# A change to a kernel

A Trainium2 kernel in Tile. Each change is traced through the code before it is run; then its result is given, and at the end why.

## The inputs

From the reference program:

~~~python
kernel_name = 'mk_conv_preact_d4_conv_nchw128_3db239'
~~~

The reference program's inputs, by name, type and shape:

~~~text
x: float32 [4, 128, 128, 128]
L0_conv_offset_w: float32 [27, 128, 3, 3]
L0_conv_offset_b: float32 [27]
L0_conv_weight: float32 [128, 128, 3, 3]
L1_conv_w3: float32 [16, 128, 5, 7]
L1_conv_w4: float32 [16, 16]
L1_conv_w5: float32 [128, 16]
L2_conv_pre_w: float32 [128]
L2_conv_pre_b: float32 [128]
L2_conv_post_w: float32 [128]
L2_conv_post_b: float32 [128]
L2_conv_dw_w: float32 [64, 1, 3, 3]
L2_conv_in_proj_w: float32 [256, 64]
L2_conv_conv_w: float32 [128, 1, 3, 3]
L2_conv_conv_b: float32 [128]
L2_conv_x_proj_w: float32 [4, 36, 128]
L2_conv_dt_w: float32 [4, 128, 4]
L2_conv_dt_b: float32 [4, 128]
L2_conv_A_logs: float32 [512, 16]
L2_conv_Ds: float32 [512]
L2_conv_out_norm_w: float32 [128]
L2_conv_out_norm_b: float32 [128]
L2_conv_out_proj_w: float32 [64, 128]
L3_conv_W: float32 [128, 128, 3, 3]
L3_conv_b: float32 [128]
~~~

## The kernel

This version passes the check below. Parts that the changes do not touch are left out, as marked.

~~~python
from contextlib import ExitStack
import numpy as np
import concourse.bass as bass
import concourse.tile as tile
from concourse import mybir
from concourse.masks import make_identity
from concourse._compat import with_exitstack
F32 = mybir.dt.float32
I32 = mybir.dt.int32
U32 = mybir.dt.uint32
AF = mybir.ActivationFunctionType
ALU = mybir.AluOpType
PSUM = bass.MemoryType.PSUM
DRAM = bass.MemoryType.DRAM
P = 128
H = 128
W = 128
HW = H * W
R = 4
N = R * W
NBLK = H // R
KK = 9
NST = 16
NDIR = 4
DTR = 4
HALF = P // 2
Q = 32
NG = 4
GN_EPS = 1e-5
PRE_EPS = 1e-6
OUT_EPS = 1e-5
MAX_OFF = max(H, W) / 4.0
THETA = 0.7
LATE = 10
RUSH = 2.0
TW = W + 1
ROWS = 16
BPS = ROWS // R
SB = 8
BPB = SB // R
LOG_EXP = "natural_log_exp_and_others"
V_PREW, V_PREB, V_POSTW, V_POSTB, V_CONVB, V_ONW, V_ONB, V_B3 = range(8)
V_DTB = 8
V_DS = 12
NVEC = 16
def taps():
    order = [4] + [t for t in range(9) if t != 4]
    return [(t, t // 3 - 1, t % 3 - 1) for t in order]
def span(shift, n):
    lo, hi = max(0, -shift), n - max(0, shift)
    return slice(lo, hi), slice(lo + shift, hi + shift)
def row_span(y0, shift, top, rows=R):
    lo, hi = max(0, -(y0 + shift)), min(rows, H - (y0 + shift))
    if lo >= hi:
        return None
    return slice(lo, hi), slice(y0 + lo + shift - top, y0 + hi + shift - top)
def keep_order(tc, started):
    last = {}
    for ins in tc.nc.cur_bb.bb.instructions[started:]:
        before = last.get(ins.engine)
        if before is not None:
            tc.add_manual_dep(
                ins,
                before,
                mybir.DependencyInfo(mybir.DependencyClass.NoSync, mybir.DependencyReason.DATA),
                reason="in order",
            )
        last[ins.engine] = ins.name
MORE = None
# ... lines 70 to 86 left out
def conv_preact_kernel(ctx: ExitStack, tc: tile.TileContext, a: dict, nb: int):
    nc = tc.nc
    x_in, out = a["x"], a["out"]
    const = ctx.enter_context(tc.tile_pool(name="const", bufs=1))
    small = ctx.enter_context(tc.tile_pool(name="small", bufs=2))
    dram = ctx.enter_context(tc.tile_pool(name="dram", bufs=2, space=DRAM))
    pss = ctx.enter_context(tc.tile_pool(name="scps", bufs=1, space=PSUM))
    psb = ctx.enter_context(tc.tile_pool(name="bgps", bufs=1, space=PSUM))
    def load(pool, src, shape, name, **kw):
        t = pool.tile(shape, F32, name=name, **kw)
        nc.sync.dma_start(t, src)
        return t
    def bank(which, name):
        return psb.tile([P, N], F32, name=name, tag=f"bank{which}")
    waiting = []
    beside = {}
    def store(dst, src, after=3, of=None):
        waiting.append([after, of, dst, src])
    def stored(of):
        return all(w[1] is not of for w in waiting)
    def tick():
        for w in waiting:
            w[0] -= 1
        due = [w for w in waiting if w[0] <= 0]
        waiting[:] = [w for w in waiting if w[0] > 0]
        for w in due:
            nc.sync.dma_start(*w[2:])
    def flush():
        while waiting:
            nc.sync.dma_start(*waiting.pop(0)[2:])
    ident = const.tile([P, P], F32, name="ident")
    make_identity(nc, ident)
    less = const.tile([P, P], F32, name="less")
# ... lines 120 to 129 left out
    def col(i):
        return vec[:, i : i + 1]
    def eps_col(value, name):
        t = const.tile([P, 1], F32, name=name)
        nc.vector.memset(t, value)
        return t
# ... lines 136 to 139 left out
    zero = const.tile([P, 2 * P], F32, name="zero")
    nc.vector.memset(zero, 0.0)
    wd = const.tile([P, NDIR, P], F32, name="wd")
    with ExitStack() as s:
        temp = s.enter_context(tc.tile_pool(name="temp", bufs=1))
# ... lines 145 to 153 left out
    ds = const.tile([P, 1], F32, name="ds")
    nc.vector.reduce_sum(ds, vec[:, V_DS : V_DS + NDIR], axis=mybir.AxisListType.X)
    def slots(n):
        for _ in range(n):
            yield None
    def blk(t, i):
        return t[:, i * N : (i + 1) * N]
    def rows_of(t, y, n):
        return t[:, y * W : (y + n) * W].rearrange("p (r w) -> p r w", w=W)
    def flat(t):
        return t.rearrange("p r w -> p (r w)")
    def rsqrt(dst, src, eps):
        nc.scalar.activation(dst, src, AF.Ln, bias=eps)
        nc.scalar.activation(dst, dst, AF.Exp, scale=-0.5)
    def gn_affine(stats, which=0):
        both = bank(which, "pmv")
        mv = small.tile([P, 2], F32, name="mv")
# ... lines 171 to 175 left out
        d = small.tile([P, 1], F32, name="gnd")
        nc.vector.tensor_sub(d, mv[:, 0:1], pm)
        e = small.tile([P, 1], F32, name="gne")
# ... lines 179 to 183 left out
        sc = small.tile([P, 1], F32, name="gnscale")
        rsqrt(sc, pv, gn_eps)
        yield None
        sh = small.tile([P, 1], F32, name="gnshift")
# ... lines 188 to 190 left out
    def new_stats(b, layer):
        return small.tile([P, NBLK, 6], F32, name=f"stats_{b}_{layer}", tag="stats", bufs=3)
    def image(name, parts=P):
        return dram.tile([parts, HW], F32, name=name)
    def layer0_table(st, spare=True):
        xb = x_in[st["b"]].rearrange("c h w -> c (h w)")
        stats = new_stats(st["b"], 0)
        table = dram.tile([TW * TW, 4 * P], F32, name="table")
# ... lines 199 to 201 left out
        with ExitStack() as s:
            lp = s.enter_context(tc.tile_pool(name="l0l", bufs=2, side="right"))
            got = {}
            def fetch(j):
                got[j] = load(lp, xb[:, 2 * j * N : 2 * (j + 1) * N], [P, 2 * N], "xst", bufs=3)
            def measure(j):
                for i in range(2):
                    nc.vector.bn_stats(stats[:, 2 * j + i, :], blk(got[j], i))
# ... lines 210 to 220 left out
            def fetch_block(i):
                got["x", i] = load(lp, blk(xb, i), [P, N], "xt", bufs=4)
            def normalise(i):
                got["n", i] = xn = lp.tile([P, N], F32, name="xn", bufs=3)
                nc.scalar.activation(xn, got["x", i], AF.Identity, bias=sh, scale=sc)
                store(blk(xnd, i), xn)
            def turn(i):
                got["t", i] = pt = bank(2, "pt") if spare else pss.tile([P, N], F32, name="pt", tag="pa", bufs=2)
                for r in range(R):
                    nc.tensor.transpose(
                        pt[:, r * P : (r + 1) * P], got["n", i][:, r * W : (r + 1) * W], ident
                    )
            def put(i):
                y = i * R
                gt = lp.tile([P, R, P], F32, name="gt", bufs=4)
                nc.scalar.copy(gt, got["t", i])
                for q in range(4):
                    ty, tx = y + 1 - q // 2, 1 - q % 2
                    store(
                        tv[ty : ty + R, tx : tx + W, q, :].rearrange("y x c -> x y c"), gt
                    )
                st["rows"] = i + 1
            for f in weave(NBLK, [[(4, put)], [(0, fetch_block), (2, normalise)], [(3, turn)]]):
                yield 0.25 + 0.75 * f
            flush()
        st["rows"] = NBLK + 1
    def layer0(st, pairs=10):
        while "table" not in st:
            yield None
        xb = x_in[st["b"]].rearrange("c h w -> c (h w)")
        table, xnd = st["table"], st["xn"]
        keep, stats_out = image("x1d"), new_stats(st["b"], 1)
        with ExitStack() as s:
            wp = s.enter_context(tc.tile_pool(name="l0w", bufs=1))
            ow = load(wp, a["ow"], [P, KK, Q], "ow_sb")
            ob = load(wp, a["ob"].partition_broadcast(P), [P, Q], "ob_sb")
            w0 = load(wp, a["w0"], [P, KK, P], "w0_sb")
            gp = s.enter_context(tc.tile_pool(name="l0g", bufs=pairs))
            pp = s.enter_context(tc.tile_pool(name="l0p", bufs=2))
            mp = s.enter_context(tc.tile_pool(name="l0m", bufs=1))
            got = {}
            def fetch_strip(j):
                y0 = j * ROWS
                top, end = max(0, y0 - 1), min(H, y0 + ROWS + 1)
                xs = pp.tile([P, ROWS + 2, W], F32, name="xs", bufs=1)
                nc.sync.dma_start(xs[:, 0 : end - top, :], rows_of(xnd, top, end - top))
                base = load(pp, a["base"][j], [P, 2, ROWS, KK], "base")
                got["s", j] = xs, base, top
            def positions(j):
                y0 = j * ROWS
                xs, base, top = got["s", j]
                got["third"] = True
                po = bank(3, "po")
                po3 = po.rearrange("p (r w) -> p r w", w=W)
                jobs = [[] for _ in range(BPS)]
                for t, ty, tx in taps():
                    for q in range(BPS):
                        rs = row_span(y0 + q * R, ty, top)
                        if rs is not None:
                            (ro, rf), (co, cf) = rs, span(tx, W)
                            jobs[q].append((po3[q * Q : (q + 1) * Q, ro, co], ow[:, t, :], xs[:, rf, cf]))
                for n in range(KK):
                    for q in range(BPS):
                        if n < len(jobs[q]):
                            dst, wt, src = jobs[q][n]
                            nc.tensor.matmul(dst, wt, src, start=n == 0, stop=n == len(jobs[q]) - 1)
                    yield
                pos_c = mp.tile([P, N], F32, name="pos_c")
                nc.scalar.copy(pos_c, po)
                yield
                pt = bank(3, "ptp")
                for r in range(R):
                    nc.tensor.transpose(pt[:, r * P : (r + 1) * P], pos_c[:, r * W : (r + 1) * W], ident)
                yield
                off = mp.tile([P, ROWS, Q], F32, name="off")
                nc.vector.tensor_tensor(
                    off,
                    pt.rearrange("p (n c) -> p n c", c=Q),
                    ob.unsqueeze(1).to_broadcast([P, ROWS, Q]),
                    ALU.add,
                )
                got["third"] = False
                mask = mp.tile([P, ROWS, KK], F32, name="mask")
                nc.scalar.activation(mask, off[:, :, 18:27], AF.Exp, scale=-1.0)
                yield
                shape = [P, 2, ROWS * KK]
                pos = mp.tile([P, 2, ROWS, KK], F32, name="pos")
                nc.vector.tensor_scalar(
# ... lines 309 to 314 left out
                whole = mp.tile(shape, I32, name="whole")
                nc.vector.tensor_copy(whole, pos)
                yield
                wts = mp.tile([P, 2, 2, ROWS * KK], F32, name="wts")
# ... lines 319 to 321 left out
                low = mp.tile(shape, F32, name="low")
                nc.vector.tensor_tensor(low, whole, far, ALU.subtract)
                yield
                held = mp.tile(shape, F32, name="held")
# ... lines 326 to 341 left out
                idx = pp.tile([P, ROWS * KK], U32, name="idx")
# ... lines 343 to 345 left out
                wt = pp.tile(shape, F32, name="wt")
                nc.vector.tensor_mul(wt, wts[:, 0:1, 0].to_broadcast(shape), wts[:, :, 1])
                got["i", j] = wt.rearrange("p q (r b k) -> p r b k q", r=R, b=BPS), idx
                got["l", j] = wts
            def lower_weights(j):
                wts = got.pop(("l", j))
                wl = bank(2, "wl")[:, 0 : 2 * ROWS * KK]
                nc.vector.tensor_mul(
                    wl.rearrange("p (q n) -> p q n", q=2),
                    wts[:, 1:2, 0].to_broadcast([P, 2, ROWS * KK]), wts[:, :, 1],
                )
                got["p"] = wl.rearrange("p (q r b k) -> p r b k q", q=2, r=R, b=BPS)
            def where(n):
                i, k = divmod(n, KK)
                return i, k, i // BPS, i % BPS
            def gather(n):
# ... lines 362 to 365 left out
                for h in range(2):
                    got["g", n, h] = g = gp.tile([P, 2, 4, P], F32, name="g")
                    for r in range(2):
                        m = ((2 * h + r) * BPS + q) * KK + k
                        nc.gpsimd.indirect_dma_start(
                            out=g[:, r].rearrange("p q c -> p (q c)"),
                            out_offset=None,
                            in_=table,
                            in_offset=bass.IndirectOffsetOnAxis(ap=idx[:, m : m + 1], axis=0),
                        )
                    if h == 1 and n >= 2:
                        g, w = neighbour(n - 2, h, 1, 1)
                        nc.gpsimd.tensor_scalar(g, g, w, None, ALU.mult)
            def neighbour(n, h, r, c):
                i, k, j, q = where(n)
                return got["g", n, h][:, r, c, :], got["i", j][0][:, 2 * h + r, q, k, c : c + 1]
            def weigh_upper(h):
                def one(n):
                    for r in range(2):
                        for c in range(2):
                            if h == 1 and r == 1 and c == 1 and n + 2 < NBLK * KK:
                                continue
                            g, w = neighbour(n, h, r, c)
                            nc.scalar.activation(g, g, AF.Copy, scale=w)
                return one
            def weigh_lower(h):
                def one(n):
                    i, k, j, q = where(n)
                    if h == 0 and n % (BPS * KK) == 0:
                        lower_weights(j)
                    g = got["g", n, h][:, :, 2:4, :]
                    wl = got["p"][:, 2 * h : 2 * h + 2, q, k, :]
                    nc.vector.tensor_mul(g, g, wl.unsqueeze(3).to_broadcast([P, 2, 2, P]))
                return one
            def turn(n):
                at = got["at"] = 1 if got.get("third") or got.get("at") == 3 else 3
                got["t", n] = pst = bank(at, "pst")
                for r in range(R):
                    g = got["g", n, r // 2]
                    for q in range(4):
                        nc.tensor.matmul(
                            pst[:, r * P : (r + 1) * P], g[:, r % 2, q, :], ident,
                            start=q == 0, stop=q == 3, is_transpose=True,
                        )
                for h in range(2):
                    del got["g", n, h]
            def copy(late):
                def one(n):
                    if ("t", n) not in got or not late and not (got["at"] == 1 and got.get("third")):
                        return
                    got["c", n] = smp = pp.tile([P, N], F32, name="smp")
                    nc.scalar.copy(smp, got.pop(("t", n)))
                return one
            def project(n):
                i, k, j, q = where(n)
                if k == 0:
                    got["a", i] = bank(0, "acc")
                nc.tensor.matmul(got["a", i], w0[:, k, :], got.pop(("c", n)), start=k == 0, stop=k == KK - 1)
            def add(n):
                i, k, j, q = where(n)
                if k < KK - 1:
                    return
                x1 = pp.tile([P, N], F32, name="x1")
                nc.vector.tensor_add(x1, got.pop(("a", i)), got.pop(("x", i)))
                nc.vector.bn_stats(stats_out[:, i, :], x1)
                store(blk(keep, i), x1)
            per, strips = BPS * KK, H // ROWS
            ahead = {}
            def look(n):
                j, m = divmod(n, per)
                if m == 0 and j + 1 < strips:
                    fetch_strip(j + 1)
                    ahead[j + 1] = positions(j + 1)
                if m > 1:
                    next(ahead.get(j + 1, iter(())), None)
                if m == per - 1:
                    for _ in ahead.get(j + 1, ()):
                        pass
            share = 0.02
            while st["rows"] < ROWS // R + 2:
                yield None
            flush()
            beside["full"] = True
            while beside.get("own") or beside.get("third"):
                yield None
            fetch_strip(0)
            for n, _ in enumerate(positions(0)):
                yield share * min(1.0, (n + 1) / 21)
            order = [[(2, weigh_upper(0)), (2, weigh_lower(0)), (3, turn), (5, project)], [(6, add), (0, gather), (4, copy(True))],
                     [(2, weigh_upper(1)), (2, weigh_lower(1))], [(0, look), (3, copy(False))], []]
            while st["rows"] <= NBLK:
                yield None
            for f in weave(NBLK * KK, order):
                yield share + (1.0 - share) * f
            flush()
            beside["full"] = False
        st["x1"], st["stats1"] = keep, stats_out
    def layer1(st):
        M = 7 * 16
        x1d, stats = st["x1"], st["stats1"]
        keep, stats_out = image("x2d"), new_stats(st["b"], 2)
        with ExitStack() as s:
            wp = s.enter_context(tc.tile_pool(name="l1w", bufs=1))
            pp = s.enter_context(tc.tile_pool(name="l1p", bufs=2))
# ... lines 470 to 472 left out
            yield from slots(3)
            pw = bank(0, "pw")
            nc.tensor.matmul(pw[0:M, 0:P], w4, w5, start=True, stop=True)
            w54 = wp.tile([M, P], F32, name="w54")
            yield None
            nc.scalar.copy(w54, pw[0:M, 0:P])
            yield None
            moved = []
            for n in range(2):
                t = wp.tile([M, SB, W], F32, name=f"moved{n}")
                nc.gpsimd.memset(t, 0.0)
                moved.append(t)
            sc, sh = yield from gn_affine(stats)
            got = {}
            def strip(i):
                y0 = i // BPB * SB
                return max(0, y0 - 4), min(H, y0 + SB + 4)
            def fetch(i):
                if i % BPB == 0:
                    top, end = strip(i)
                    got["x", i // BPB] = xr = pp.tile([P, SB + 8, W], F32, name="xr")
                    nc.sync.dma_start(xr[:, 0 : end - top, :], rows_of(x1d, top, end - top))
            def normalise(i):
                j = i // BPB
                top, end = strip(i)
                if i % BPB == 0:
                    got["n", j] = pp.tile([P, SB + 8, W], F32, name="xn1", bufs=3)
                half = (end - top + 1) // 2
                o = slice(0, half) if i % BPB == 0 else slice(half, end - top)
                for y in range(o.start, o.stop, R):
                    sl = slice(y, min(y + R, o.stop))
                    nc.scalar.activation(
                        got["n", j][:, sl, :], got["x", j][:, sl, :], AF.Identity, bias=sh, scale=sc
                    )
            def rows_in(i):
                xn, top = got["n", i // BPB], strip(i)[0]
                got["p", i] = p1 = bank(i % 2 * 2, "p1")[0:M].rearrange("p (r w) -> p r w", w=W)
                use = [(ky, row_span(i * R, 2 * ky - 4, top)) for ky in (2, 0, 1, 3, 4)]
                use = [x for x in use if x[1] is not None]
                for n, (ky, (o, f)) in enumerate(use):
                    nc.tensor.matmul(
                        p1[:, o, :], w3[:, ky, :], xn[:, f, :], start=n == 0, stop=n == len(use) - 1
                    )
                    yield
            def copy(i):
                j, q = divmod(i, BPB)
                if q == 0:
                    got["t", j] = pp.tile([M, SB, W], F32, name="t")
                nc.scalar.copy(got["t", j][:, q * R : (q + 1) * R, :], got.pop(("p", i)))
            def move(i):
                j, q = divmod(i, BPB)
                if q == BPB - 1:
                    for kx in range(7):
                        o, f = span(3 * kx - 9, W)
                        part = slice(kx * 16, (kx + 1) * 16)
                        store(moved[j % 2][part, :, o], got["t", j][part, :, f])
            def fetch_block(i):
                got["r", i] = load(pp, blk(x1d, i), [P, N], "xr1", bufs=4)
            def columns_in(i):
                j, q = divmod(i, BPB)
                got["q", i] = p2 = bank(1, "p2")
                nc.tensor.matmul(
                    p2, w54, flat(moved[j % 2][:, q * R : (q + 1) * R, :]), start=True, stop=True
                )
            def add(i):
                x2 = pp.tile([P, N], F32, name="x2")
                nc.vector.tensor_add(x2, got.pop(("q", i)), got.pop(("r", i)))
                nc.vector.bn_stats(stats_out[:, i, :], x2)
                store(blk(keep, i), x2)
# ... lines 542 to 546 left out
    def layer2_pre(st):
        CH = 32
# ... lines 549 to 551 left out
        nd = dram.tile([P, (H + 2) * W], F32, name="nd")
        st["z"], st["y1"], st["u"], st["out"] = zd, yd, (urow, ucol), 0
        low = slice(0, HALF)
        with ExitStack() as s:
            wp = s.enter_context(tc.tile_pool(name="l2w", bufs=1))
            pp = s.enter_context(tc.tile_pool(name="l2p", bufs=2))
# ... lines 558 to 560 left out
            convw = wp.tile([P, 6, P], F32, name="convw_sb")
# ... lines 562 to 565 left out
            diag = wp.tile([P, 3, P], F32, name="diag")
# ... lines 567 to 575 left out
            cms = wp.tile([P, P], F32, name="cms")
# ... lines 577 to 580 left out
            shc = wp.tile([P, 1], F32, name="shc")
# ... lines 582 to 584 left out
            def fetch(i):
                got["x", i] = load(pp, blk(x2d, i), [P, N], "xr2", bufs=3)
            def centre(i):
                got["d", i] = pd = bank(2, "pd2")
                nc.tensor.matmul(pd, cms, got.pop(("x", i)), start=True, stop=True)
            def square(i):
                pd = got.pop(("d", i))
                got["d", i] = d = pp.tile([P, N], F32, name="d2", bufs=3)
                nc.scalar.activation(d, pd, AF.Identity, bias=shc)
                got["s", i] = sq = pp.tile([P, N], F32, name="sq2", bufs=3)
                nc.scalar.activation(sq, pd, AF.Square, bias=shc)
            def spread_variance(i):
                got["v", i] = pv = bank(2, "pv2")
                nc.tensor.matmul(pv, jmat, got["s", i], start=True, stop=True)
            def invert(i):
                rsqrt(got["s", i], got.pop(("v", i)), pre_eps)
            def scale(i):
                d = got["d", i]
                nc.gpsimd.tensor_mul(d, d, got.pop(("s", i)))
            def affine(i):
                d = got.pop(("d", i))
                nc.scalar.activation(d, d, AF.Identity, bias=col(V_PREB), scale=col(V_PREW))
                store(nd[:, (i * R + 1) * W : ((i + 1) * R + 1) * W], d, 1, nd)
            def windows(i):
                if not stored(nd):
                    flush()
                got["w", i] = a, b = [pp.tile([P, R + 1, W], F32, name=f"win{h}", bufs=3) for h in range(2)]
                for t, of, own in ((a, slice(HALF, P), slice(HALF, P)), (b, low, low)):
                    other = low if t is a else slice(HALF, P)
                    nc.sync.dma_start(t[own], rows_of(nd[of], i * R + 1, R + 1))
                    nc.sync.dma_start(t[other], rows_of(nd[of], i * R, R + 1))
# ... lines 616 to 631 left out
            def copy(i):
                j, q = divmod(i, BPB)
                if q == 0:
                    got["us", j] = pp.tile([P, SB, W], F32, name="u2")
                    got["zs", j] = pp.tile([P, SB, W], F32, name="z2")
                sl = slice(q * R, (q + 1) * R)
                nc.scalar.activation(
                    flat(got["us", j][:, sl, :]), got.pop(("u", i)), AF.Identity, bias=col(V_CONVB)
                )
                yt = pp.tile([P, N], F32, name="yt")
                nc.scalar.copy(yt, got.pop(("y", i)))
                store(blk(yd, i)[low], yt[low])
                out = W if i == 0 else 0
                store(yd[HALF:P, i * N - W + out : (i + 1) * N - W], yt[HALF:P, out:])
            def gate(i):
                got["z", i] = pz = bank(2, "pz")
                nc.tensor.matmul(pz, inz, flat(got.pop(("w", i))[0][:, 0:R, :]), start=True, stop=True)
            def finish_strip(i):
# ... lines 650 to 669 left out
                if y0 % CH == 0:
                    got["c"] = pp.tile([P, W, CH], F32, name="cols", bufs=1)
# ... lines 672 to 688 left out
    def scan(pull):
        hp = ctx.enter_context(tc.tile_pool(name="sch", bufs=5, side="right"))
        bp = ctx.enter_context(tc.tile_pool(name="scb", bufs=2, side="right"))
        sp = ctx.enter_context(tc.tile_pool(name="scp", bufs=2, side="right"))
        seq = []
        for st in sts:
            for k in (0, 1, 3, 2):
                back = k >= 2
                order = reversed(range(NBLK)) if back else range(NBLK)
                seq += [(st, k, i, back) for i in order]
        carries = {}
        blocks = [{} for _ in seq] + [None]
        ahead = {"turn": -1, "made": 0}
        def decays(at):
            beside["decays"] = lambda: decays(at + 1)
            while ahead["made"] < min(at + 2, len(seq) * NST):
                decay(ahead["made"])
                ahead["made"] += 1
        def fetch(t):
            if t < len(seq):
                st, k, i, _ = seq[t]
                while st.get("out", 0) < (i + 1 if k == 0 else NBLK + 1):
                    pull()
                    tick()
                if "y" not in st:
                    st["y"] = image("yrow"), image("ycol")
                    st["bc"] = [dram.tile([NBLK, 2, 2, NST, N], F32, name=f"bcd{o}") for o in range(2)]
                us = st["u"]
                if not stored(us[0]):
                    flush()
                blocks[t]["u"] = load(sp, blk(us[k % 2], i), [P, N], "u", bufs=4)
        def prepare(t, early=False):
            st, k, i, back = seq[t]
            c = blocks[t]
            if (st["b"], k) not in carries:
                carries[st["b"], k] = carry = small.tile([P, NST], F32, name="carry")
                nc.vector.memset(carry, 0.0)
            c["carry"] = carries[st["b"], k]
            c["bc"] = st["bc"][k % 2][i, k // 2]
            u = c["u"]
            own = beside.get("own")
            beside["prepares"] = own
            def place(name):
                return bank(3, name) if own else pss.tile([P, N], F32, name=name, tag="dub")
            yield None
            if own:
                yield None
            pdt = place("pdt")
            nc.tensor.matmul(pdt, wd[:, k, :], u, start=True, stop=True)
            yield None
            dtb = col(V_DTB + k)
            e = sp.tile([P, N], F32, name="e", bufs=1)
            nc.scalar.activation(e, pdt, AF.Abs, bias=dtb)
            above = sp.tile([P, N], F32, name="above", bufs=1)
            nc.scalar.activation(above, pdt, AF.Relu, bias=dtb)
            yield None
            nc.scalar.activation(e, e, AF.Exp, scale=-1.0)
            yield None
            one_e = sp.tile([P, N], F32, name="one_e", bufs=1)
            nc.scalar.activation(one_e, e, AF.Identity, bias=1.0)
            yield None
            if not back:
                px = place("pxbc")
                nc.tensor.matmul(px, xbc[:, k, :], u, start=True, stop=True)
            ln = sp.tile([P, N], F32, name="ln", bufs=1)
            nc.scalar.activation(ln, one_e, AF.Ln)
            yield None
            if not back:
                bc = sp.tile([4 * NST, N], F32, name="bc", bufs=1)
                nc.scalar.copy(bc, px[0 : 4 * NST])
                store(st["bc"][k][i].rearrange("d j s t -> (d j s) t"), bc)
            nc.scalar.activation(one_e, one_e, AF.Identity, bias=minus)
            yield from slots(1 if own else 2 if early else 4)
            pd = place("psum")
            for n, (t, sign) in enumerate(((e, ident), (one_e, less), (ln, ident), (above, ident))):
                nc.tensor.matmul(pd, sign, t, start=n == 0, stop=n == 3)
            yield from slots(1 if early else 2)
            steps = sp.tile([P, 2, N], F32, name="steps", bufs=1)
            delta, du = steps[:, 0, :], steps[:, 1, :]
            nc.scalar.copy(delta, pd)
            beside["prepares"] = False
            yield from slots(2 if early else 1)
            nc.gpsimd.tensor_mul(du, delta, u)
            c["steps"] = sd = dram.tile([P, 2 * N], F32, name="stepsd", bufs=4)
            store(sd, steps.rearrange("p j t -> p (j t)"), 2)
        def spread_steps(t, g):
            blocks[t]["d", g] = p = sp.tile([P, N], F32, name="delta", bufs=6)
            src = blocks[t]["steps"][g * Q : (g + 1) * Q, 0:N]
            nc.sync.dma_start(p, src.unsqueeze(1).to_broadcast([Q, P // Q, N]))
        def spread_products(t):
            blocks[t]["du"] = p = sp.tile([P, NG, N], F32, name="du", bufs=1)
            for g in range(NG):
                src = blocks[t]["steps"][g * Q : (g + 1) * Q, N : 2 * N]
                nc.sync.dma_start(p[:, g, :], src.unsqueeze(1).to_broadcast([Q, P // Q, N]))
        def states_up(t, j):
            c = blocks[t]
            c["pb", j] = p = pss.tile([P, N], F32, name="dub", tag="dub")
            nc.tensor.matmul(p, xb[:, seq[t][1], j, :], c["u"], start=True, stop=True)
        def inputs(t, j, engine):
            c = blocks[t]
            c["h", j] = h = hp.tile([P, NG, N], F32, name="h")
            b = c["pb", j] if engine is nc.vector else c["bb"]
            engine.tensor_mul(h, c["du"], b.unsqueeze(1).to_broadcast([P, NG, N]))
        def spread_inputs(t):
            blocks[t]["bb"] = p = bp.tile([P, N], F32, name="bb", bufs=1)
            src = blocks[t]["bc"][0].rearrange("(s n) t -> s n t", n=NG)[:, NG - 1, :]
            nc.sync.dma_start(p, src.unsqueeze(0).to_broadcast([Q, P // Q, N]))
        def spread_outputs(t):
            blocks[t]["cb"] = p = bp.tile([P, NG, N], F32, name="cb")
            src = blocks[t]["bc"][1].rearrange("(s n) t -> s (n t)", n=NG)
            nc.sync.dma_start(
                p.rearrange("p n t -> p (n t)"), src.unsqueeze(0).to_broadcast([Q, P // Q, NG * N])
            )
        def decay(n):
            t, n = divmod(n, NST)
            j, g = divmod(n, NG)
            k = seq[t][1]
            turn = (ahead["turn"] + 1) % 3
            if turn == 2 and (not beside.get("own") or beside.get("prepares")):
                turn = 0
            ahead["turn"] = turn
            if turn == 2:
                beside["third"] = beside.get("third", 0) + 1
                blocks[t]["third", n] = True
            pa = bank(3, "pa3") if turn == 2 else pss.tile([P, N], F32, name="pa", bufs=2)
            at = g * NG + j
            nc.scalar.activation(pa, blocks[t]["d", g], AF.Exp, scale=neg_a[:, k, at : at + 1])
            blocks[t]["a", n] = pa
        def sums(t, j):
            c = blocks[t]
            second = seq[t][3]
            if j == 0:
                c["y"] = pss.tile([P, N], F32, name="yacc")
            last = j == NG - 1
            for g in range(NG):
                nc.tensor.matmul(
                    c["y"][g * Q : (g + 1) * Q, :], gather, c["h", j][:, g, :],
                    start=j == 0, stop=last and not second,
                )
            if last and second:
                nc.tensor.matmul(c["y"], ident, c["before"], start=False, stop=True)
        def finish(t):
            st, k, i, back = seq[t]
            y = sp.tile([P, N], F32, name="y", bufs=1)
            nc.scalar.copy(y, blocks[t]["y"])
            store(blk(st["y"][k % 2], i), y, of=st["y"])
            blocks[t] = None
            st["summed"] = t % (NDIR * NBLK) + 1 - 3 * NBLK
        def carry_on(t, j, engine=nc.gpsimd):
            end = 0 if seq[t][3] else N - 1
            h = blocks[t]["h", j]
            copy = nc.scalar.copy if engine is nc.scalar else engine.tensor_copy
            copy(blocks[t]["carry"][:, j * NG : (j + 1) * NG].unsqueeze(2), h[:, :, end : end + 1])
        def outputs(t, j, engine=nc.gpsimd):
            c = blocks[t]
            h = c["h", j]
            engine.tensor_mul(h, h, c["cb"][:, j, :].unsqueeze(1).to_broadcast([P, NG, N]))
# ... lines 846 to 858 left out
        spread_products(0)
        states_up(0, 0)
        decays(-1)
        total = len(seq) * NST
        for t, (st, k, i, back) in enumerate(seq):
            c = blocks[t]
            carry = c["carry"]
            on_vector = beside.get("busy") == "POOL"
            own = beside["own"] = bool(beside.get("spare")) and not beside.get("full")
            c["by"] = nc.vector if on_vector else nc.gpsimd
            more = prepare(t + 2, on_vector) if t + 2 < len(seq) else iter(())
            if t > 0:
                fetch(t + 3)
            for j in range(NG):
                then = (t, j + 1) if j + 1 < NG else (t + 1, 0)
                before = (t, j - 1) if j else (t - 1, NG - 1)
                earlier = (t, j - 2) if j > 1 else (t - 1, j + NG - 2)
                if ("h", j) not in c:
                    inputs(t, j, nc.vector)
                h = c["h", j]
                if t + 1 < len(seq) and j in (1, 2):
                    spread_steps(t + 1, j - 1)
                at = t * NST + j * NG
                decays(at)
                if j == 1 and t + 1 < len(seq):
                    spread_inputs(t + 1)
                if j == 2 and t + 1 < len(seq):
                    spread_outputs(t + 1)
                if j == 3 and back:
                    c["before"] = load(sp, blk(st["y"][k % 2], i), [P, N], "before", bufs=1)
                for g in range(NG):
                    n = j * NG + g
                    if g == 1:
                        decays(at + 1)
                        if t + 1 < len(seq) and j == 3:
                            spread_steps(t + 1, 2)
                            spread_steps(t + 1, 3)
                        if t + 1 < len(seq) and j == (2 if c["by"] is nc.gpsimd else 3):
                            spread_products(t + 1)
                        next(more, None)
                        if before[0] >= 0:
                            carry_on(*before, c["by"])
                            outputs(*before, c["by"])
                        if earlier[0] >= 0 and not own:
                            sums(*earlier)
                        if own and j == 2 and t > 0:
                            finish(t - 1)
                    if n and g in (0, 3):
                        next(more, None)
                    if g == 3 and not own and then[0] < len(seq) and not (then[1] == NG - 1 and c["by"] is nc.gpsimd):
                        states_up(*then)
                    if g == 2:
                        decays(at + 2)
                        if j == 0 and c["by"] is nc.gpsimd:
                            inputs(t, NG - 1, nc.gpsimd)
                        next(more, None)
                        if own and then[0] < len(seq) and not (then[1] == NG - 1 and c["by"] is nc.gpsimd):
                            states_up(*then)
                    o, f = h[:, g, :], c["a", n]
                    if back:
                        o, f = o[:, ::-1], f[:, ::-1]
                    nc.vector.tensor_tensor_scan(o, f, o, carry[:, n : n + 1], ALU.mult, ALU.add)
                    if ("third", n) in c:
                        beside["third"] -= 1
                    if g == 3:
                        decays(at + 3)
                        if own and earlier[0] >= 0:
                            sums(*earlier)
                        if not own and j == 1 and t > 0:
                            finish(t - 1)
                    yield (t * NST + n + 1) / total
            for _ in more:
                pass
        t = len(seq) - 1
        carry_on(t, NG - 1)
        outputs(t, NG - 1)
# ... lines 935 to 938 left out
    def layer2_post(st, engine=nc.gpsimd):
        CH = 16
        BPC = CH // R
# ... lines 942 to 944 left out
        with ExitStack() as s:
            wp = s.enter_context(tc.tile_pool(name="l2tw", bufs=1))
            lp = s.enter_context(tc.tile_pool(name="l2tl", bufs=3))
            pp = s.enter_context(tc.tile_pool(name="l2tp", bufs=2))
# ... lines 949 to 951 left out
            cmd = wp.tile([P, P], F32, name="cmd")
            nc.vector.tensor_scalar_mul(cmd, cmat, ds)
            po = bank(0, "po0")
            nc.tensor.matmul(po[:, 0:P], outt, cmat, start=True, stop=True)
            pe = bank(1, "pe0")
            nc.tensor.matmul(pe[:, 0:P], event, cmat, start=True, stop=True)
            yield from slots(2)
            owc = wp.tile([P, P], F32, name="owc")
            nc.scalar.copy(owc, po[:, 0:P])
            yield None
            evc = wp.tile([P, P], F32, name="evc")
            nc.scalar.copy(evc, pe[:, 0:P])
            got = {}
            def fetch_columns(n):
                y, q = (NBLK - 1 - n) * R // CH * CH, n % BPC
                if q == 0:
                    got["c", y] = lp.tile([P, W, CH], F32, name="ycols", bufs=2)
                part = slice(q * W // BPC, (q + 1) * W // BPC)
                nc.sync.dma_start(
                    got["c", y][:, part, :], ycol.rearrange("p (w h) -> p w h", h=H)[:, part, y : y + CH]
                )
            def fetch(i):
                got["in", i] = (
                    got["c", i * R // CH * CH],
                    load(lp, blk(yrow, i), [P, N], "yrl"),
                    load(lp, blk(urow, i), [P, N], "url"),
                )
            def fetch_gate(i):
                got["z", i] = load(lp, blk(st["z"], i), [P, N], "zl", bufs=5)
                got["y", i] = load(lp, blk(st["y1"], i), [P, N], "yl", bufs=5)
            def fetch_skip(i):
                got["x", i] = load(lp, blk(st["x2"], i), [P, N], "xl", bufs=4)
            def centre(i):
                cols, yr, ur = got.pop(("in", i))
                got["p", i] = pd = bank(0, "pd3")
                nc.tensor.matmul(pd, cmat, yr, start=True, stop=False)
                nc.tensor.matmul(pd, cmd, ur, start=False, stop=False)
                o = i * R % CH
                nc.tensor.matmul(
                    pd.rearrange("p (r w) -> p r w", w=W), cmat,
                    cols[:, :, o : o + R].rearrange("p w h -> p h w"), start=False, stop=True,
                )
            def square(i):
                p = got["p", i]
                got["d", i] = d = pp.tile([P, N], F32, name="d3", bufs=3)
                if engine is nc.gpsimd:
                    nc.scalar.copy(d, p)
                    got["p", i] = d
                got["s", i] = sq = pp.tile([P, N], F32, name="sq3", bufs=3)
                nc.scalar.activation(sq, p, AF.Square)
            def spread_variance(i):
                got["v", i] = pv = bank(1, "pv3")
                nc.tensor.matmul(pv, jmat, got["s", i], start=True, stop=True)
            def invert(i):
                rsqrt(got["s", i], got.pop(("v", i)), out_eps)
            def whiten(i):
                engine.tensor_mul(got["d", i], got.pop(("p", i)), got.pop(("s", i)))
            def colour(i):
                d = got["d", i]
                nc.scalar.activation(d, d, AF.Identity, bias=col(V_ONB), scale=col(V_ONW))
            def gated(i):
                d = got["d", i]
                nc.gpsimd.tensor_mul(d, d, got.pop(("z", i)))
            def project(i):
                got["q", i] = pj = bank(2, "pj3")
                nc.tensor.matmul(pj, owc, got.pop(("d", i)), start=True, stop=False)
                nc.tensor.matmul(pj, evc, got.pop(("y", i)), start=False, stop=True)
            def square_out(i):
                p = got["q", i]
                got["e", i] = d = pp.tile([P, N], F32, name="d4", bufs=4)
                if engine is nc.gpsimd:
                    nc.scalar.copy(d, p)
                    got["q", i] = d
                got["t", i] = sq = pp.tile([P, N], F32, name="sq4", bufs=3)
                nc.scalar.activation(sq, p, AF.Square)
            def spread_out(i):
                got["w", i] = pv = bank(1, "pv4")
                nc.tensor.matmul(pv, jmat, got["t", i], start=True, stop=True)
            def invert_out(i):
                rsqrt(got["t", i], got.pop(("w", i)), pre_eps)
            def scale(i):
                engine.tensor_mul(got["e", i], got.pop(("q", i)), got.pop(("t", i)))
            def affine(i):
                d = got["e", i]
                nc.scalar.activation(d, d, AF.Identity, bias=col(V_POSTB), scale=col(V_POSTW))
            def add(i):
                d = got.pop(("e", i))
                nc.gpsimd.tensor_add(d, d, got.pop(("x", i)))
                got["o", i] = d
            def measure(i):
                d = got.pop(("o", i))
                nc.vector.bn_stats(stats_out[:, i, :], d)
                store(blk(keep, i), d)
            def r(what):
                return lambda n: what(NBLK - 1 - n)
            def ready(n):
                return st["summed"] > min(max(n - 2, -1), NBLK - 1) and stored(st["y"])
# ... lines 1049 to 1062 left out
    def layer3(st):
        x3d, stats = st["x3"], st["stats3"]
        ob = out[st["b"]].rearrange("c h w -> c (h w)")
        with ExitStack() as s:
            wp = s.enter_context(tc.tile_pool(name="l3w", bufs=1))
            pp = s.enter_context(tc.tile_pool(name="l3p", bufs=2))
# ... lines 1069 to 1074 left out
            edge = wp.tile([P, P], F32, name="edge")
# ... lines 1076 to 1078 left out
            def strip(i):
                y0 = i // BPB * SB
                return max(0, y0 - 1), min(H, y0 + SB + 1)
            def fetch(i):
                if i % BPB == 0:
                    top, end = strip(i)
                    got["x", i // BPB] = xr = pp.tile([P, SB + 2, W], F32, name="xr3", bufs=4)
                    nc.sync.dma_start(xr[:, 0 : end - top, :], rows_of(x3d, top, end - top))
            def normalise(i):
                j = i // BPB
                top, end = strip(i)
                if i % BPB == 0:
                    got["n", j] = pp.tile([P, SB + 2, W], F32, name="xn3", bufs=3)
                half = (end - top + 1) // 2
                o = slice(0, half) if i % BPB == 0 else slice(half, end - top)
                nc.scalar.activation(
                    got["n", j][:, o, :], got["x", j][:, o, :], AF.Identity, bias=sh, scale=sc
                )
# ... lines 1097 to 1115 left out
            def add(i):
                y, top = i * R, strip(i)[0]
                o = pp.tile([P, N], F32, name="o")
                at = slice(y - top, y - top + R)
                nc.vector.scalar_tensor_tensor(
                    o, flat(got.pop(("p", i))), col(V_B3), flat(got["x", i // BPB][:, at, :]), ALU.add, ALU.add
                )
                store(blk(ob, i), o)
# ... lines 1124 to 1127 left out
    def chain(parts):
        total = sum(w for _, w in parts)
        done = 0.0
        for stage, w in parts:
            for f in stage:
                yield None if f is None else (done + w * f) / total
            done += w
    def abreast(one, other):
        at, then = 0.0, 0.0
# ... lines 1137 to 1148 left out
    def rest(stage, when):
        first = 0.0
        while not when():
            first = next(stage) or first
            tick()
        return ((f - first) / (1.0 - first) for f in stage)
    def drain(gen):
        for _ in gen:
            tick()
    def together(main, side, share):
        at, had = 0.0, 0.0
        def pull():
            nonlocal at
            f = next(side, 1.0)
            at = at if f is None else f
            return f is not None
# ... lines 1165 to 1172 left out
    last = nb - 1
    def loads(engine, stage, spare=False):
        for f in stage:
            beside["busy"], beside["spare"] = engine, spare
            yield f
        beside["busy"], beside["spare"] = None, False
    def head(b):
        st = sts[b]
        table = [(loads(None, layer0_table(st), True), 12)] if b < 2 else []
        return table + [(loads("POOL", layer0(st)), 28), (loads("PE", layer1(st), True), 14),
                (loads("PE", layer2_pre(st), True), 36)]
    def tail(b):
        load = "PE" if b + 1 < last else None
        engine = nc.vector if load else nc.gpsimd
        post, conv = loads(load, layer2_post(sts[b], engine), True), layer3(sts[b])
        if b + 2 > last:
            return [(post, 16), (loads(load, conv, True), 22)]
        return [(post, 16), (loads(load, abreast(conv, layer0_table(sts[b + 2])), True), 34)]
# ... lines 1191 to 1199 left out
    def around(b):
        side = [(begun, 18)] if b == 0 else tail(b - 1)
        if b < last:
            return side + head(b + 1)
        load, rounds = sum(w for _, w in side), NBLK + 10
        side = [(stage, (NDIR * NBLK + LATE - rounds) * w / load) for stage, w in side]
        return side + [(loads(None, layer2_post(sts[b]), True), rounds)]
# ... lines 1207 to 1211 left out
def layouts(i):
    def c(v):
        return np.ascontiguousarray(v)
    def taps_first(w):
        o, ci, kh, kw = w.shape
        return c(w.transpose(1, 2, 3, 0).reshape(ci, kh * kw, o))
    def rows(v, top, shape):
        z = np.zeros(shape, v.dtype)
        z[top : top + v.shape[0]] = v
        return z
# ... lines 1222 to 1231 left out
    x["w4"] = c(np.tile(i["L1_conv_w4"], (1, 7)))
    x["w5"] = c(i["L1_conv_w5"].T)
    x["inx"] = c(np.tile(i["L2_conv_in_proj_w"][:P].T, (2, 1)))
# ... lines 1235 to 1245 left out
    x["xb"] = c(np.tile(bs, (1, 1, 1, Q)))
# ... lines 1247 to 1259 left out
    x["event"] = c(np.tile((np.repeat(np.eye(HALF, dtype=f), 2, axis=1) * (np.arange(P) % 2 == 0).astype(f)).T, (1, 2)))
    x["eye2"] = np.tile(np.eye(HALF, dtype=f), (2, 1))
# ... lines 1262 to 1268 left out
def kernel(**inputs):
# ... lines 1270 to 1276 left out
    for name, v in arrays.items():
        feed[f"in_{name}_dram"] = v
        args[name] = nc.dram_tensor(f"in_{name}_dram", v.shape, _mybir.dt.from_np(v.dtype), kind="ExternalInput").ap()
    args["out"] = nc.dram_tensor("out_0_dram", arrays["x"].shape, F32, kind="ExternalOutput").ap()
# ... lines 1281 to 1285 left out
~~~

## The check

Each version is built for the chip and then run in the instruction-level simulator with its race detector on. The run must end, and the outputs must be finite and agree with the reference within bounds. A version can fail by a data race, a semaphore race, a deadlock, NaN or inf, wrong values, a read of memory that it has not written, or a refusal by the build. The simulator fills memory that was never written with NaN and refuses most reads of bytes that still belong to an earlier tile. Tile gives a tile its slot at its first write; tiles of one tag take their slots in the order in which the code first writes them, while other ready work may be reordered; a deadlock over slots is found when the kernel is built. The race detector takes semaphore waits and drains, with what follows from them, as order. Queue order serves between TensorE's matmuls and transposes, except in the row-tile case below; on another engine it does not order a compute instruction's write after an earlier compute instruction's read, whatever the distance. It also counts as data races, when nothing orders them, two engines on one PSUM bank and 32-partition quadrant, reads included; two matmuls from different row tiles of one tiling mode into one bank and quadrant; and two Pool instructions in which different Q7 cores both read or both write the same 16 partitions, the cores being counted from each operand's start partition. A wait on an engine's compute instruction covers its earlier compute instructions. Most reads of SBUF or PSUM bytes last written under another tensor's name are refused, padding included.

## Change 1, to the kernel above

~~~diff
--- before.py
+++ after.py
@@ -269,6 +269,8 @@
             def positions(j):
                 y0 = j * ROWS
                 xs, base, top = got["s", j]
+                for n in [key[1] for key in got if key[0] == "t" and isinstance(key, tuple)]:
+                    copy(True)(n)
                 got["third"] = True
                 po = bank(3, "po")
                 po3 = po.rearrange("p (r w) -> p r w", w=W)
@@ -349,7 +351,7 @@
                 got["l", j] = wts
             def lower_weights(j):
                 wts = got.pop(("l", j))
-                wl = bank(2, "wl")[:, 0 : 2 * ROWS * KK]
+                wl = mp.tile([P, 2 * ROWS * KK], F32, name="wl")
                 nc.vector.tensor_mul(
                     wl.rearrange("p (q n) -> p q n", q=2),
                     wts[:, 1:2, 0].to_broadcast([P, 2, ROWS * KK]), wts[:, :, 1],
@@ -446,7 +448,7 @@
                 yield None
             flush()
             beside["full"] = True
-            while beside.get("own") or beside.get("third"):
+            while beside.get("own") == 3 or beside.get("third"):
                 yield None
             fetch_strip(0)
             for n, _ in enumerate(positions(0)):
@@ -459,6 +461,8 @@
                 yield share + (1.0 - share) * f
             flush()
             beside["full"] = False
+            while beside.get("own") == 2 and beside.get("prepares"):
+                yield None
         st["x1"], st["stats1"] = keep, stats_out
     def layer1(st):
         M = 7 * 16
@@ -729,7 +733,7 @@
             own = beside.get("own")
             beside["prepares"] = own
             def place(name):
-                return bank(3, name) if own else pss.tile([P, N], F32, name=name, tag="dub")
+                return bank(own, name) if own else pss.tile([P, N], F32, name=name, tag="dub")
             yield None
             if own:
                 yield None
@@ -804,7 +808,7 @@
             j, g = divmod(n, NG)
             k = seq[t][1]
             turn = (ahead["turn"] + 1) % 3
-            if turn == 2 and (not beside.get("own") or beside.get("prepares")):
+            if turn == 2 and (beside.get("own") != 3 or beside.get("prepares")):
                 turn = 0
             ahead["turn"] = turn
             if turn == 2:
@@ -864,7 +868,8 @@
             c = blocks[t]
             carry = c["carry"]
             on_vector = beside.get("busy") == "POOL"
-            own = beside["own"] = bool(beside.get("spare")) and not beside.get("full")
+            own = beside["own"] = 2 if beside.get("full") else 3 if beside.get("spare") else 0
+            beside["prepares"] = own if t + 2 < len(seq) else 0
             c["by"] = nc.vector if on_vector else nc.gpsimd
             more = prepare(t + 2, on_vector) if t + 2 < len(seq) else iter(())
             if t > 0:
@@ -896,6 +901,8 @@
                         if t + 1 < len(seq) and j == (2 if c["by"] is nc.gpsimd else 3):
                             spread_products(t + 1)
                         next(more, None)
+                        if own == 2 and then[0] < len(seq):
+                            states_up(*then)
                         if before[0] >= 0:
                             carry_on(*before, c["by"])
                             outputs(*before, c["by"])
@@ -912,7 +919,7 @@
                         if j == 0 and c["by"] is nc.gpsimd:
                             inputs(t, NG - 1, nc.gpsimd)
                         next(more, None)
-                        if own and then[0] < len(seq) and not (then[1] == NG - 1 and c["by"] is nc.gpsimd):
+                        if own == 3 and then[0] < len(seq) and not (then[1] == NG - 1 and c["by"] is nc.gpsimd):
                             states_up(*then)
                     o, f = h[:, g, :], c["a", n]
                     if back:
~~~

### Trace

1. The hunks.
- a. `positions`: evacuates any pending `("t", n)` through `copy(True)` before `po` takes `bank3`. Touches `got` keys and tag `smp` (2 slots).
- b. `wl` moves from PSUM `bank2` to SBUF pool `mp`, [128, 288] fp32.
- c. `layer0` waits only while `own == 3` or `third`.
- d. `layer0` ends by waiting while `own == 2` and `prepares`.
- e. `place` uses `bank(own, name)`.
- f. `decay` uses `bank3` only when `own == 3`.
- g. `own` becomes 2, 3 or 0, and `prepares` is set at the block start.
- h. `states_up` (tag `dub`, 1 slot) moves to `g == 1` when `own == 2`.
- i. The `g == 2` call is limited to `own == 3`.

2. Hunk a, the key test. Can `key[1]` fail on a string key? The keys include `"third"`, `"at"` and `"p"`. `"third"[0] == "t"` is true, but `isinstance(key, tuple)` is false, so the filter drops it before `key[1]` is evaluated. The list is complete before `copy` pops. Layer0 has its own `got = {}`, so `layer0_table`'s `("t", i)` keys are not seen.

3. Hunk a, slots. `look` creates the generator at m = 0, and its body starts at m = 2. At that point the pending key is `("t", n-3)`, if `turn` ran earlier in the round. `copy(False)` follows `look` in its list and already copied that tile when `at == 1` and `third` was set. The new lines also copy it when `at == 3`, so `pst` is read before `po` rewrites `bank3`. The later `copy(True)` finds the key gone and returns. Can `smp` reach three live tiles? In round n, `project` consumes `("c", n-5)`, `copy(True)` makes n-4, and the early copy makes n-3. That is two live tiles if `project` comes first, as the list order prints it. `weave` is left out. The two-slot count holds for the printed order.

4. Hunk b, legality and space. The tile is 288 × 4 = 1152 bytes per partition. The total cannot be formed from the printed lines, so a refusal for space stays possible.
- `lower_weights` writes all 288 columns under the name `wl` before `weigh_lower` reads them.
- It has one slot, and writer and readers are all on VectorE. The old strip's last reader, n = 36j − 1 with h = 1, is traced one round before the new write at n = 36j.
- `tensor_mul(g, g, wl…)` now has two SBUF inputs. Both start at partition 0. The Trainium skill, "VectorE: DVE Perf Modes", ties the hang to inputs starting in different quadrants, so that case does not arise.

5. Hunks c and g, entry to `layer0`. `full` is set, and the side yields None until a block start gives `own = 2` and `third` is 0. The previous block's `for _ in more` has finished its `bank3` preparation by then. Can a `pa3` still be pending? `third` counts each one until its scan is traced, and hunk f stops new ones once `own != 3`. `po` therefore follows the last scan that reads `pa3`. If `own` was 0, nothing of the scan sits in `bank3`.

6. `bank2` while `full` is set. `wl` has left it. For b = 1, `layer0_table`'s `pt` uses `bank2`, but `chain` runs that stage to its end before `layer0` starts, so each `put` is already traced. Whether any stage beside `layer0` holds `bank2` for later images depends on lines that are left out. Within `prepare`, the order on the tag is:
- `pdt` written, then read by Abs and Relu;
- `px` written two yields later, then copied to `bc`;
- `pd` written, then copied to `delta`.

Each tile is read before the next is written.

7. Hunks d and g, exit from `layer0`. `full` goes False in the middle of a block with `own == 2`. `prepares` is 2 from the block start until just after `nc.scalar.copy(delta, pd)`. Layer1's `p1` (banks 0 and 2) is traced only after that. The next block sees `own` = 0 or 3. Could this wait spin for ever while tracing? It would if the main generator were itself pulling the side inside `fetch`. `fetch(t + 3)` pulls only for `st["out"]` of the image about to be scanned. That needs the side still in `layer0` three blocks before the image's scan begins. The weights in `head` put `layer0` early, followed by 14 + 36 units. The pacing in `together` is left out.

8. Hunk h, tag `dub` with `own == 2`. `place` no longer uses it, so only `states_up` does. In `layer0`, `busy == "POOL"`, so `by` is VectorE.
- j = 0: `inputs(t, 0)` reads `pb,0` at the top, and g = 1 writes `pb,1`.
- j = 2: g = 1 writes `pb,3`, which is read at the top of j = 3.
- j = 3: g = 1 writes `(t+1, 0)` from `blocks[t+1]["u"]`, already fetched.

On TensorE the call now stands between `prepare`'s matmuls and waits only on an earlier-traced VectorE read.

9. A block with `own == 2` and `by` GpSimd. `busy` is set after the side's yield, and `full` is set within `layer0`, so `busy` is "POOL" whenever `full` is seen. If the case did occur, j = 2 would write a `pb,3` with no reader. It would be released at once and do no harm.

10. Transitions between blocks.
- own 2 followed by own 0: `pb(t+1, 0)` is read at the top of j = 0, before `place` takes `dub` at a later `next(more)`.
- own 0 followed by own 2: g = 3 of j = 3 wrote it once.

Every block calls `states_up` by exactly one rule, since `own` is fixed for the block.

11. `sums` and `finish` on the one-slot `yacc`, now in the `own` order during `layer0`.
- At j = 0 and 1, g = 3: `sums(t-1, 2)` and `sums(t-1, 3)`.
- At j = 2, g = 1: `finish(t-1)`.
- At j = 2, g = 3: `sums(t, 0)` writes the new tile after that copy.

Is `before` (1 slot) overwritten early? It is loaded at j = 3, and `sums(t-1, 3)` read the old one at j = 1. For `h` (5 slots): at the top of j, tiles j−2, j−1 and j are live, plus one more when GpSimd makes tile 3 early. That is four at most.

12. `prepare` timing with `own == 2`. It has 11 yields at `early`, against about 15 `next(more)` calls in a block. `steps` is stored with `after` = 2 and first read by `spread_steps` a block later, at j = 1. `bc` is read at j = 1 and 2 of that block. Both DRAM stores are traced well before their reads.

13. Forecast. No fault is certain on the printed lines. The possible ones, in the order they would be met:
- an SBUF refusal from the 1152 bytes;
- a slot deadlock on `bank2` or `smp` through the unseen `weave` and pacing.

The riskiest new access is `place` in `bank2` against layer1's `p1`. It is closed by `while beside.get("own") == 2 and beside.get("prepares")` together with `beside["prepares"] = own` at the block start. A pass is expected.

Verdict before the run: it passes the check (chance of passing: 66 in 100).

### Result

The version passed the check. It also gave the right result on a Trainium2 chip.

## Why change 1 passed

A near version deadlocked:

~~~text
DeadlockException: Deadlock detected!
Tile po_31262 (needed by I-31263, InstMatmult from kernel.py::286) is waiting for a slot of tag 'bank3' of pool 'bgps' (bufs=1); all of that tag's slots are held by pst_31218.
Tile g_31443 (needed by I-31446, InstDMACopy from kernel.py::370) is waiting for a slot of tag 'g' (without tag= or offset=, a tile's tag is its name) of pool 'l0g' (bufs=10); all of that tag's slots are held by g_31112, g_31119, g_31182, g_31189, g_31241, g_31248, g_31313, g_31320, g_31377, g_31384.
If the tiles on a line above must be live at the same time, raise bufs= for their tag or give some of them another tag.
  line 1286, in kernel: with _tile.TileContext(nc) as tc:
~~~

From that version to this one:

~~~diff
--- before.py
+++ after.py
@@ -270,4 +270,6 @@
                 y0 = j * ROWS
                 xs, base, top = got["s", j]
+                for n in [key[1] for key in got if key[0] == "t" and isinstance(key, tuple)]:
+                    copy(True)(n)
                 got["third"] = True
                 po = bank(3, "po")
~~~

The weak spot is tag `bank3`, one slot (`bufs=1` in the message), shared by `pst` and `po`. In the message `po`'s first matmul waits for the slot that `pst` holds, and Tile releases a tile only after all its accessors.

`positions` starts at m = 2 and clears `third` on its 12th step, m = 13. If `turn` precedes `look` in a round (`weave` is left out), `pst` takes `bank3` at even m from 14, so also at the next m = 2. `copy(False)` skips it there because `at == 3`. Without the hunk, its only ScalarE reader, `copy(True)`, is traced a round after `po`'s matmul. The message shows this state: po_31262 waits on pst_31218.

The message does not name the cycle. Likely a ScalarE instruction queued ahead of that copy depends on a matmul queued behind `po`. The `g` line likely follows: `turn` frees `g` and stands behind `po`.

The added `copy(True)(n)` traces the reader before `po = bank(3, "po")`, so the slot waits only on earlier work.

The original kernel has the same late copy and no printed line guards it. Likely its interleaving with the scan left no such dependency in the gap; this change alters that through `place` and `states_up`. That explanation is not run.

The trace in hindsight. Step 3 decided it: "`pst` is read before `po` rewrites `bank3`". Step 13 named `bank2` against `p1` as riskiest; the near version failed on `bank3`.

False steps:
- Step 5, "yields None until a block start gives `own = 2`": the loop waits only while `own == 3` or `third`; with `own` 0 it leaves as soon as `third` is 0.
- Step 6, "`px` written two yields later": three yields after Abs and Relu, four after `pdt`.

The 1152 bytes, 11 yields and 15 `next(more)` calls recount correctly. Steps 3, 6, 7 and 12 rested on left-out lines (`weave`, `together`). The result settles the SBUF space, the `bank2` and `smp` slots and the wait in step 7.

To carry over. When a change shifts how two interleaved stages are paced, check each one-slot PSUM tag for a tile whose last reader is traced after the next tile's first write. Such an order may have built only under the old interleaving; here it deadlocked until the reader was traced first.
